# A change to a kernel

A Trainium2 kernel in raw Bass. Each change is traced through the code before it is run; then its result is given, and at the end why.

## The inputs

From the reference program:

~~~python
kernel_name = 'mk_lm_tower_d1_tok_ids1024_r4_56763c'
~~~

The reference program's inputs, by name, type and shape:

~~~text
x: int32 [8, 1024]
L0_tok_emb0: float32 [12500, 256]
L0_tok_emb1: float32 [12500, 64]
L0_tok_emb2: float32 [20000, 16]
L0_tok_emb3: float32 [5000, 4]
L0_tok_proj0: float32 [256, 256]
L0_tok_proj1: float32 [256, 64]
L0_tok_proj2: float32 [256, 16]
L0_tok_proj3: float32 [256, 4]
L0_attn_Wk: float32 [256, 256]
L0_attn_bk: float32 [256]
L0_attn_Wv: float32 [256, 256]
L0_attn_bv: float32 [256]
L0_attn_Wq: float32 [256, 256]
L0_attn_bq: float32 [256]
L0_attn_Wkp: float32 [256, 256]
L0_attn_bkp: float32 [256]
L0_attn_Wqp: float32 [256, 256]
L0_attn_bqp: float32 [256]
L0_attn_phase_scale: float32 [256]
L0_attn_ln_g: float32 [256]
L0_attn_ln_b: float32 [256]
L0_attn_Wo: float32 [256, 256]
L0_attn_bo: float32 [256]
L0_ffn_centroids: float32 [8, 256]
L0_ffn_ln_g: float32 [256]
L0_ffn_ln_b: float32 [256]
L0_ffn_w1: float32 [8, 256, 1024]
L0_ffn_b1: float32 [8, 1024]
L0_ffn_w2: float32 [8, 1024, 256]
L0_ffn_b2: float32 [8, 256]
~~~

## The kernel

This version passes the check below. Parts that the changes do not touch are left out, as marked.

~~~python
from collections import namedtuple
from contextlib import ExitStack
import math
import concourse.bass as bass
from concourse import mybir
F32 = mybir.dt.float32
BF16 = mybir.dt.bfloat16
I32 = mybir.dt.int32
F32R = mybir.dt.float32r
U32 = mybir.dt.uint32
ALU = mybir.AluOpType
ACT = mybir.ActivationFunctionType
AX = mybir.AxisListType
P = 128
D = 256
KC = D // P
SUBS = 4
MT = SUBS * P
CHUNK = 64
EPS = 1e-5
ROW = D + 4
NE = 8
CE = NE + D
STEPS = 11
BIG = -3.0e38
def tower(nc, t):
    T = t["tok"].shape[0] * t["tok"].shape[1]
    NT = T // P
    NM = T // MT
    V, W = t["table"].shape
    E, _, F = t["w1"].shape
    C = T // E
    FC = F // P
    CT_ = C // P
    WCH = [(a, min(P, W - a)) for a in range(0, W, P)]
    assert C % MT == 0 and C // MT == 2 and W <= 3 * P and E == NE
    h1_rows = nc.dram_tensor("h1_rows", (T, ROW), F32, kind="Internal").ap()
    ctx = ExitStack()
    with ctx:
        def sb(name, shape, dt=F32):
            return ctx.enter_context(nc.sbuf_tensor(name, shape, dt))
        def sem(name):
            return ctx.enter_context(nc.semaphore(name))
        banks = [ctx.enter_context(nc.psum_tensor(f"bank{i}", [P, 512], F32)) for i in range(8)]
# ... lines 45 to 47 left out
        row_of = sb("row_of", [P, NT], I32)
        ident = sb("ident", [P, P])
        ones = sb("ones", [P, P])
        mean_w = sb("mean_w", [P, P])
        ones16 = sb("ones16", [P, P], BF16)
# ... lines 53 to 68 left out
        BK, BV, BQ, BKP, BQP, PS, LG, LB, FG, FB, BO = range(11)
# ... lines 70 to 128 left out
        def sba(name, shape, dt=F32):
            return phase.enter_context(nc.sbuf_tensor(name, shape, dt))
# ... lines 131 to 173 left out
        names = """tok_loaded proj_loaded table_loaded wo_loaded woT_loaded keys_loaded wv_loaded consts vec_loaded prep_act prep_dve gained centred table_ready cent_ready out_ready mixed folded mean_psum bias_psum table_psum out_psum mix_psum kbias_psum query_psum key_psum row_ready
            eT_psum eT_ready h0_psum h0_stats h0_meanvar h0_steps h0_scales h0_plus xhat_ready r1_ready
            xT_psum xT_ready kqv_psum tanh_done turn_whole turn_frac turn_abs sin_ready cos_ready
            bound_ready mem_ready mr_cos mi_sin retrieved
            rT_psum r_stats r_meanvar r_steps r_scale wo_psum h1_ready h1_stats h1_meanvar row_steps row_scales
            score_step scores_saved pool_go dve_go pe_go
            cand_ready above_ready cnt_ready cnt_psum flag_ready inc_ready thr_ready thr_first
            masked_ready gteq_ready rank_psum place_steps place_of_ready taken_ready onehot_ready list_psum listf_ready list_ready
            nb_ready resb_ready nbT_psum nbT_ready w1hi_ready w1lo_ready nhi_ready nlo_ready mm1_psum gelu_done hhi_ready hlo_ready w2hi_ready w2lo_ready down_done mm2_psum final_done b2hi_ready b2neg_ready sel_init""".split()
        S = namedtuple("Sems", names)(*[sem(n) for n in names])
# ... lines 184 to 192 left out
        def run(stage, m, *which):
            if 0 <= m < NM:
                stage(m, *which)
        def later(m):
            return m if m > 0 else -1
        def embed_bank(m, s):
            return banks[(2, 6, 1, 7)[s]] if m == 0 else banks[2 + 4 * (s % 2)]
        def rT_bank(m, pair):
            return banks[2] if m == NM - 1 and pair else banks[1]
        def mix_bank(m, s):
            if m < NM - 2:
                return banks[7]
            return banks[(7, 2, 6, 5)[s]] if m == NM - 2 else banks[(3, 4, 0, 7)[s]]
        def each(stage, e, *which):
            if 0 <= e < E:
                stage(e, *which)
        LISTS = 4
        JS = NT // LISTS
        def wait_after(eng, s, v):
            if not isinstance(v, int) or v > 0:
                eng.wait_ge(s, v)
        def wait_down(eng, k, f):
            if k >= 0 and f < FC - 1:
                eng.wait_ge(S.down_done, (FC - 1) * k + f + 1)
            elif k >= 0:
                eng.wait_ge(S.mm2_psum, SUBS * (k + 1))
        @block.sync
        def _(sp):
# ... lines 221 to 228 left out
            def load_expert(e):
                b = e % 2
                wait_after(sp, S.w1lo_ready, KC * e)
                sp.dma_start(w1s[:, :, :], t["w1"][e].rearrange("(k p) f -> p k f", p=P)).then_inc(w1_loaded[b], 16)
                wait_after(sp, S.w2lo_ready, 4 * (e - 1))
                sp.dma_start(w2s[:, b, :, :], t["w2"][e].rearrange("(k p) f -> p k f", p=P)).then_inc(w2_loaded[b], 16)
                wait_after(sp, S.gelu_done, 2 * FC * (e - 1))
                sp.dma_start(b1s[:, b, :], t["b1"][e]).then_inc(b_loaded[b], 16)
                wait_after(sp, S.b2neg_ready, e - 1)
                sp.dma_start(b2s[:, b, :], t["b2"][e].partition_broadcast(2)).then_inc(b_loaded[b], 16)
            sp.wait_ge(e_rows[1][SUBS - 1], 16)
            load_expert(0)
            def store(m):
                dst = h1_rows[m * MT:(m + 1) * MT, :].rearrange("(s p) c -> p s c", p=P)
                sp.wait_ge(S.row_scales, m + 1)
                sp.dma_start(dst, hrow[:, m % 2, :, NE:NE + ROW]).then_inc(h_stored[m % 2], 16)
            for m in range(NM):
                store(m)
            for e in range(1, E):
# ... lines 248 to 252 left out
        def _(pl):
            def const(ins):
                constants[0] += 1
                ins.then_inc(S.consts, 1)
                return constants[0]
            const(pl.memset(ident[:, :], 0.0))
            const(pl.memset(later16[:, :], -1.0))
            const(pl.memset(resets[:, :], 1.0))
            const(pl.memset(ones[:, :], 1.0))
            const(pl.memset(mean_w[:, :], 1.0 / D))
            const(pl.memset(ones16[:, :], 1.0))
# ... lines 264 to 277 left out
            pl.wait_ge(S.consts, n)
            const(pl.affine_select(out=ident[:, :], in_=ident[:, :], compare_op=ALU.not_equal, fill=1.0,
                                   base=0, pattern=[[-1, P]], channel_multiplier=1))
            const(pl.affine_select(out=later16[:, :], in_=later16[:, :], compare_op=ALU.is_gt, fill=0.0,
                                   base=0, pattern=[[-1, P]], channel_multiplier=1))
            const(pl.memset(resets[:, 0:2 * MT:CHUNK], 0.0))
            def gather_rows(m, s):
                wait_after(pl, S.eT_psum, SUBS * (m - 2) + s + 1)
                pl.indirect_dma_start(erow[:, m % 2, s, 0:W], None, t["table"],
                                      bass.IndirectOffsetOnAxis(ap=row_of[:, m * SUBS + s:m * SUBS + s + 1], axis=0)
                                      ).then_inc(e_rows[m % 2][s], 16)
            def pw(out, in_):
                k = in_.shape[1]
                return pl.tensor_tensor(out, in_, neg_half[:, 0:k], ALU.pow)
            def embed_scales(m, pair):
                a = slice(2 * pair, 2 * pair + 2)
                g = slice(m * SUBS + 2 * pair, m * SUBS + 2 * pair + 2)
                pl.wait_ge(S.h0_meanvar, SUBS * m + 2 * pair + 2)
                base = [0]
                def link(ins):
                    _link(pl, S.h0_steps, 6 * m + 3 * pair, base, ins)
                link(pl.tensor_tensor(sc_e[:, 0, a], mv_e[:, a, 1], eps[:, 0:2], ALU.add))
                pl.tensor_tensor(sc_e[:, 2, a], mv_e[:, a, 0], minus1[:, 0:2], ALU.mult).then_inc(S.h0_steps, 1)
                base[0] += 1
                link(pw(sc_e[:, 1, a], sc_e[:, 0, a]))
                pl.tensor_tensor(shift[:, g], sc_e[:, 2, a], sc_e[:, 1, a], ALU.mult).then_inc(S.h0_scales, 1)
            def embed_plus(m, pair):
                a = slice(2 * pair, 2 * pair + 2)
                pl.tensor_tensor(sc_e[:, 3, a], sc_e[:, 1, a], plus1[:, 0:2], ALU.add).then_inc(S.h0_plus, 1)
            def retrieved_scale(m):
                pl.wait_ge(S.r_meanvar, SUBS * (m + 1))
                base = [0]
                _link(pl, S.r_steps, m, base,
                      pl.tensor_tensor(sc_r[:, m % 2, 0, :], mv_r[:, m % 2, :, 1], eps_r[:, :], ALU.add))
                pw(sc_r[:, m % 2, 1, :], sc_r[:, m % 2, 0, :]).then_inc(S.r_scale, 1)
# ... lines 313 to 320 left out
                def link(ins):
                    _link(pl, S.row_steps, 5 * m, base, ins)
                def count(ins):
                    ins.then_inc(S.row_steps, 1)
                    base[0] += 1
# ... lines 326 to 334 left out
            def save_scores(m):
                b = m % 2
                pl.wait_ge(S.row_scales, m + 1)
                pl.tensor_tensor(scaled[:, :, :], hrow[:, b, :, 0:NE],
                                 hrow[:, b, :, CE:CE + 1].broadcast_to([P, SUBS, E]), ALU.mult
                                 ).then_inc(S.score_step, 1)
                pl.wait_ge(S.score_step, m + 1)
                pl.tensor_tensor(scores[:, :, m * SUBS:(m + 1) * SUBS].rearrange("p e s -> p s e"), scaled[:, :, :],
                                 cent_b[:, :].unsqueeze(1).broadcast_to([P, SUBS, E]), ALU.add
                                 ).then_inc(S.scores_saved, 1)
# ... lines 345 to 351 left out
                def link(ins):
                    _link(pl, S.row_steps, 5 * m, base, ins)
# ... lines 354 to 371 left out
            for m in range(2):
                for s in range(SUBS):
                    gather_rows(m, s)
            for pair in range(2):
                embed_scales(0, pair)
                embed_plus(0, pair)
            for u in range(NM + 4):
                run(gather_rows, u + 1 if u > 0 else -1, 3)
                run(embed_scales, later(u), 1)
                run(embed_plus, later(u), 1)
                run(retrieved_scale, u - 2)
                run(gather_rows, u + 2, 0)
                if u - 3 == NM - 1:
                    last_scores(u - 3)
                else:
                    run(row_scalars, u - 3)
                    run(save_scores, u - 3)
# ... lines 389 to 392 left out
            def gather(e, kb, s):
                if kb == 0 and s == 0:
                    pl.wait_ge(S.list_ready, e + 1)
                wait_after(pl, S.final_done, SUBS * (2 * (e - 1) + kb) + s + 1 if e else 0)
                pl.sem_inc(S.pool_go, 1)
                which = bass.IndirectOffsetOnAxis(ap=lists[:, e % 3, kb * SUBS + s:kb * SUBS + s + 1], axis=0)
                pl.indirect_dma_start(grow[:, kb, s, :], None, h1_rows, which).then_inc(g_rows[kb][s], 16)
            def scatter(e, kb, s):
                pl.wait_ge(S.final_done, SUBS * (2 * e + kb) + s + 1)
                pl.sem_inc(S.pool_go, 1)
                to = bass.IndirectOffsetOnAxis(ap=lists[:, e % 3, kb * SUBS + s:kb * SUBS + s + 1], axis=0)
                pl.indirect_dma_start(t["out"], to, orow[:, kb, s, :], None).then_inc(o_stored[kb][s], 16)
            for b in range(2):
                pl.wait_ge(h_stored[b], 16 * (NM // 2))
            for x in range(-2, E):
                each(gather, x + 1, 0, 3)
# ... lines 409 to 424 left out
        def _(ac):
# ... lines 426 to 432 left out
            for dst, n in ((fb_bc, FB), (lnb_bc, LB), (bo_cols, BO)):
                for k in range(KC):
                    ac.activation(dst[:, k, :], ones[:, :], ACT.Copy, scale=vecs[:, n, k:k + 1]
                                  ).then_inc(S.prep_act, 1)
            def ev_eT(m, s):
                ac.wait_ge(S.eT_psum, SUBS * m + s + 1)
                wait_after(ac, S.h0_psum, SUBS * m + s - 1)
                nfull = 2 * P
                ac.activation(eT[:, s % 2, 0:nfull], banks[0][:, 0:nfull], ACT.Copy)
                ac.activation(eT[0:WCH[2][1], s % 2, nfull:nfull + P], banks[0][0:WCH[2][1], nfull:nfull + P],
                              ACT.Copy).then_inc(S.eT_ready, 1)
            def make_xhat(m, s):
                ac.wait_ge(S.h0_scales, 2 * m + s // 2 + 1)
                if s == 0:
                    wait_after(ac, S.xT_psum, 2 * (m - 1))
                ac.activation(xhat[:, m % 2, s, :], embed_bank(m, s)[:, NE:CE], ACT.Identity,
                              scale=sc_e[:, 1, s:s + 1], bias=shift[:, m * SUBS + s:m * SUBS + s + 1]
                              ).then_inc(S.xhat_ready, 1)
            def round_xT(m, k):
                ac.wait_ge(S.xT_psum, 2 * m + k + 1)
                if k == 0:
                    wait_after(ac, S.kqv_psum, 6 * m)
                ac.activation(xT[:, k, :], banks[3 + k][:, :], ACT.Copy).then_inc(S.xT_ready, 1)
            def tanhs(m, n):
                kq, c = n // 2, n % 2
                ac.wait_ge(S.kqv_psum, 6 * m + n + 1)
                wait_after(ac, S.turn_frac, 4 * (m - 1) + n + 1)
                ac.activation(tanh_[:, kq, c * MT:(c + 1) * MT], banks[(5, 3, 4, 5)[n]][:, :], ACT.Tanh,
                              bias=fbias[:, kq, c:c + 1]).then_inc(S.tanh_done, 1)
            def whole_turns(m, n):
                kq, c = n // 2, n % 2
                a = slice(c * MT, (c + 1) * MT)
                ac.wait_ge(S.tanh_done, 4 * m + n + 1)
                wait_after(ac, S.turn_frac, 4 * m + n - 1)
                ac.activation(turns[:, a], tanh_[:, kq, a], ACT.Copy, scale=turns_of[:, c:c + 1]
                              ).then_inc(S.turn_whole, 1)
            def sine(m, kq):
                if kq == 0:
                    wait_after(ac, S.bound_ready, 4 * m)
                else:
                    wait_after(ac, S.mi_sin, m)
                ac.wait_ge(S.turn_frac, 4 * m + 2 * kq + 2)
                ac.activation(sin_[:, kq, :], frac[:, kq, :], ACT.Sin, scale=2 * math.pi).then_inc(S.sin_ready, 1)
            def absolute(m, kq):
                ac.wait_ge(S.turn_frac, 4 * m + 2 * kq + 2)
                wait_after(ac, S.cos_ready, 2 * m + kq)
                ac.activation(fabs[:, :], frac[:, kq, :], ACT.Abs).then_inc(S.turn_abs, 1)
            def cosine(m, kq):
                if kq == 0:
                    wait_after(ac, S.bound_ready, 4 * m)
                else:
                    wait_after(ac, S.mr_cos, m)
                ac.wait_ge(S.turn_abs, 2 * m + kq + 1)
                ac.activation(cos_[:, kq, :], fabs[:, :], ACT.Sin, scale=-2 * math.pi,
                              bias=half_pi[:, 0:1]).then_inc(S.cos_ready, 1)
            for s in range(SUBS):
                ev_eT(0, s)
            for s in range(SUBS):
                make_xhat(0, s)
            for u in range(NM + 3):
                run(ev_eT, later(u), 0)
                run(tanhs, u - 2, 3)
# ... lines 495 to 515 left out
                run(cosine, u - 1, 0)
            ac.activation(minus_r[:, :], ones[0:2, :], ACT.Copy, scale=-1.0).then_inc(S.place_of_ready, 1)
            ac.wait_ge(S.scores_saved, NM)
            ac.activation(place_of[:, :, :], iota_i[:, :].unsqueeze(2).broadcast_to([P, P, NT]), ACT.Copy
                          ).then_inc(S.place_of_ready, 1)
            def round_w1(e, c):
                if c == 0:
                    ac.wait_ge(w1_loaded[e % 2], 16 * (e // 2 + 1))
                    wait_after(ac, S.mm1_psum, 2 * FC * (e - 1))
                ac.activation(w1hi[:, e % 2, c, :], w1s[:, c, :], ACT.Copy).then_inc(S.w1hi_ready, 1)
            def round_w2(e, p):
                a = slice(2 * p, 2 * p + 2)
                if p == 0:
                    ac.wait_ge(w2_loaded[e % 2], 16 * (e // 2 + 1))
                wait_down(ac, 2 * e - 1, 2 * p + 1)
                ac.activation(w2hi[:, a, :], w2s[:, e % 2, a, :], ACT.Copy).then_inc(S.w2hi_ready, 1)
            def round_b2(e):
                ac.wait_ge(b_loaded[e % 2], 32 * (e // 2 + 1))
                wait_after(ac, S.b2neg_ready, e)
                ac.activation(b2hi[:, :], b2s[:, e % 2, :], ACT.Copy).then_inc(S.b2hi_ready, 1)
            def prepare_sum(e, kb, s):
                ac.wait_ge(g_rows[kb][s], 16 * (e + 1))
                wait_after(ac, S.final_done, SUBS * (2 * (e - 1) + kb) + s + 1 if e else 0)
                ac.activation(resb[:, kb, s, 0:D], grow[:, kb, s, 0:D], ACT.Identity, scale=grow[:, kb, s, D + 2:D + 3],
                              bias=grow[:, kb, s, D + 3:D + 4]).then_inc(S.resb_ready, 1)
            def normalise(e, kb, s):
                k = 2 * e + kb
                ac.wait_ge(g_rows[kb][s], 16 * (e + 1))
                if s == 0:
                    wait_after(ac, S.nbT_psum, KC * k)
                ac.activation(nb[:, s, :], grow[:, kb, s, 0:D], ACT.Identity, scale=grow[:, kb, s, D:D + 1],
                              bias=grow[:, kb, s, D + 1:D + 2]).then_inc(S.nb_ready, 1)
            def evac_nbT(e, kb, c):
                k = 2 * e + kb
                ac.wait_ge(S.nbT_psum, KC * k + c + 1)
                wait_after(ac, S.nlo_ready, KC * (k - 1) + c + 1)
                ac.activation(nbT[:, c, :], banks[6][:, :], ACT.Identity, scale=vecs[:, FG, c:c + 1],
                              bias=vecs[:, FB, c:c + 1]).then_inc(S.nbT_ready, 1)
            def round_nbT(e, kb, c):
                k = 2 * e + kb
                ac.wait_ge(S.nbT_ready, KC * k + c + 1)
                if c == 0:
                    wait_after(ac, S.mm1_psum, FC * k)
                ac.activation(nhi[:, c, :], nbT[:, c, :], ACT.Copy).then_inc(S.nhi_ready, 1)
            def gelu(e, kb, f):
                g = FC * (2 * e + kb) + f
                if kb == 0 and f == 0:
                    ac.wait_ge(b_loaded[e % 2], 32 * (e // 2 + 1))
                ac.wait_ge(S.mm1_psum, g + 1)
                wait_after(ac, S.hlo_ready, g - 1)
                ac.activation(hf[:, f % 2, :], banks[f % 2][:, :], ACT.Gelu_apprx_tanh, bias=b1s[:, e % 2, f:f + 1]
                              ).then_inc(S.gelu_done, 1)
            def round_h(e, kb, f):
                k = 2 * e + kb
                ac.wait_ge(S.gelu_done, FC * k + f + 1)
                wait_down(ac, k - 1, f)
                ac.activation(hhi[:, f, :], hf[:, f % 2, :], ACT.Copy).then_inc(S.hhi_ready, 1)
# ... lines 573 to 637 left out
        def _(ve):
            pc = [0]
            def prep(ins):
                pc[0] += 1
                ins.then_inc(S.prep_dve, 1)
                ve.wait_ge(S.prep_dve, pc[0])
            ve.wait_ge(S.tok_loaded, 16)
            rows = V - 1
            def rl(ins, n):
                ins.then_inc(S.row_ready, 1)
                ve.wait_ge(S.row_ready, n)
# ... lines 649 to 654 left out
            def gain_centroids():
                ve.wait_ge(S.vec_loaded, 32)
                for k in range(KC):
                    ve.tensor_scalar(gcent[:, k, :], centT[:, k, :], vecs[:, FG, k:k + 1], None, ALU.mult
                                     ).then_inc(S.gained, 1)
            def scale_projection():
                ve.wait_ge(S.proj_loaded, 16 * len(WCH))
                for k, (a, n) in enumerate(WCH):
                    ve.tensor_scalar(proj[0:n, k, NE:CE], proj[0:n, k, NE:CE], math.sqrt(D), None, ALU.mult
                                     ).then_inc(S.table_ready, 1)
            def centre_centroids():
                ve.wait_ge(S.gained, KC)
                ve.wait_ge(S.mean_psum, 1)
                for k in range(KC):
                    ve.tensor_tensor(centp[:, k, :], gcent[:, k, :], banks[3][:, 0:E], ALU.subtract
                                     ).then_inc(S.centred, 1)
            def keep_bias():
                ve.wait_ge(S.bias_psum, 1)
                ve.tensor_copy(cent_b[:, :], banks[5][:, 0:E]).then_inc(S.cent_ready, 1)
            def score_columns():
                ve.wait_ge(S.table_psum, 1)
                for k, (a, n) in enumerate(WCH):
                    ve.tensor_scalar(proj[0:n, k, 0:NE], banks[7][0:n, k * E:(k + 1) * E], math.sqrt(D), None, ALU.mult
                                     ).then_inc(S.table_ready, 1)
            def out_columns():
                ve.wait_ge(S.woT_loaded, 32)
                ve.wait_ge(S.out_psum, 1)
                for k in range(KC):
                    ve.tensor_copy(woT[:, k, 0:NE], banks[4][:, k * E:(k + 1) * E]).then_inc(S.out_ready, 1)
                ve.tensor_copy(bo8[:, :], banks[4][:, KC * E:(KC + 1) * E]).then_inc(S.out_ready, 1)
                ve.wait_ge(S.out_ready, KC + 1)
                for k in range(KC):
                    ve.tensor_scalar(gwo[:, k, :], woT[:, k, :], vecs[:, LG, k:k + 1], None, ALU.mult
                                     ).then_inc(S.out_ready, 1)
            def fold_mix():
                ve.wait_ge(S.mix_psum, 1)
                ve.wait_ge(S.out_ready, 2 * KC + 1)
                for k in range(KC):
                    ve.tensor_tensor(wout[:, k, :], gwo[:, k, :], banks[5][:, 0:CE], ALU.subtract).then_inc(S.mixed, 1)
                ve.wait_ge(S.mix_psum, 2)
                ve.tensor_tensor(crow[:, NE:CE], bo_bc[:, :], banks[3][:, NE:CE], ALU.add).then_inc(S.mixed, 1)
                ve.tensor_tensor(crow[:, 0:NE], bo8[:, :], banks[3][:, 0:NE], ALU.add).then_inc(S.mixed, 1)
                ve.wait_ge(S.mixed, KC + 2)
# ... lines 698 to 711 left out
            def search_constants():
# ... lines 713 to 722 left out
                prep(ve.tensor_scalar(flips[:, 1:2].bitcast(I32), flips[:, 1:2].bitcast(I32), (1 << 31) - 1, None,
                                      ALU.bitwise_xor))
            def stats(m, pair, stat_sem, mv_sem, src, st, mv):
                for s in (2 * pair, 2 * pair + 1):
                    ve.bn_stats(st[:, s, :], src(s)).then_inc(stat_sem, 1)
                ve.wait_ge(stat_sem, SUBS * m + 2 * pair + 2)
                ve.sem_inc(S.dve_go, 1)
                for s in (2 * pair, 2 * pair + 1):
                    ve.bn_aggr(mv[:, s, :], st[:, s, :]).then_inc(mv_sem, 1)
            def embed_stats(m, pair):
                ve.wait_ge(S.h0_psum, SUBS * m + 2 * pair + 2)
                stats(m, pair, S.h0_stats, S.h0_meanvar, lambda s: embed_bank(m, s)[:, NE:CE], st_e, mv_e)
            def residual(m, s):
                ve.wait_ge(S.h0_plus, 2 * m + s // 2 + 1)
                ve.wait_ge(S.xhat_ready, SUBS * m + s + 1)
                wait_after(ve, S.h1_ready, SUBS * (m - 3) + s + 1)
                ve.scalar_tensor_tensor(r1[:, m % 3, s, :], embed_bank(m, s)[:, 0:CE], sc_e[:, 3, s:s + 1],
                                        crow[:, :], ALU.mult, ALU.add).then_inc(S.r1_ready, 1)
            def fraction(m, n):
                kq, c = n // 2, n % 2
                a = slice(c * MT, (c + 1) * MT)
                wait_after(ve, S.sin_ready, 2 * (m - 1) + kq + 1)
                wait_after(ve, S.turn_abs, 2 * (m - 1) + kq + 1)
                ve.wait_ge(S.turn_whole, 4 * m + n + 1)
                ve.scalar_tensor_tensor(frac[:, kq, a], tanh_[:, kq, a], turns_of[:, c:c + 1], turns[:, a],
                                        ALU.mult, ALU.subtract).then_inc(S.turn_frac, 1)
            def bind(m, c, n):
                a = slice(c * MT, (c + 1) * MT)
                ve.wait_ge((S.cos_ready, S.sin_ready)[n], 2 * m + 1)
                ve.wait_ge(S.kqv_psum, 6 * m + 5 + c)
                ve.scalar_tensor_tensor(bound[:, n, a], banks[3 + c][:, :], vecs[:, BV, c:c + 1], (cos_, sin_)[n][:, 0, a],
                                        ALU.add, ALU.mult).then_inc(S.bound_ready, 1)
            def sum_chunks(m, n):
                ve.wait_ge(S.bound_ready, 4 * m + 3 + n)
                ve.tensor_tensor_scan(mem[:, n, :], resets[:, :], bound[:, n, :], 0.0, ALU.mult, ALU.add
                                      ).then_inc(S.mem_ready, 1)
            def real_part(m):
                ve.wait_ge(S.mem_ready, 2 * m + 1)
                ve.wait_ge(S.cos_ready, 2 * m + 2)
                wait_after(ve, S.retrieved, m)
                ve.tensor_tensor(part[:, 0, :], mem[:, 0, :], cos_[:, 1, :], ALU.mult).then_inc(S.mr_cos, 1)
            def imag_part(m):
                ve.wait_ge(S.mem_ready, 2 * m + 2)
                ve.wait_ge(S.sin_ready, 2 * m + 2)
                ve.tensor_tensor(part[:, 1, :], mem[:, 1, :], sin_[:, 1, :], ALU.mult).then_inc(S.mi_sin, 1)
            def retrieve(m):
                ve.wait_ge(S.mr_cos, m + 1)
                ve.wait_ge(S.mi_sin, m + 1)
                if m >= 2:
                    ve.wait_ge(S.wo_psum, SUBS * (m - 1))
                    ve.wait_ge(S.rT_psum, 2 * (m - 1))
                ve.tensor_tensor(ret[:, m % 2, :, :].rearrange("p k m -> p (k m)"), part[:, 0, :], part[:, 1, :], ALU.add
                                 ).then_inc(S.retrieved, 1)
            def retrieved_stats(m, pair):
                ve.wait_ge(S.rT_psum, 2 * m + pair + 1)
                stats(m, pair, S.r_stats, S.r_meanvar, lambda s: rT_bank(m, pair)[:, (s % 2) * D:(s % 2 + 1) * D], st_r,
                      mv_r[:, m % 2])
            def mix_residual(m, s):
                ve.wait_ge(S.r_scale, m + 1)
                ve.wait_ge(S.r1_ready, SUBS * m + s + 1)
                if m >= 2:
                    ve.wait_ge(h_stored[m % 2], 16 * (m // 2))
                    ve.wait_ge(S.scores_saved, m - 1)
                ve.wait_ge(S.wo_psum, SUBS * m + s + 1)
                ve.scalar_tensor_tensor(hrow[:, m % 2, s, 0:CE], mix_bank(m, s)[:, 0:CE], sc_r[:, m % 2, 1, s:s + 1],
                                        r1[:, m % 3, s, :], ALU.mult, ALU.add).then_inc(S.h1_ready, 1)
            def mixed_stats(m, pair):
                ve.wait_ge(S.h1_ready, SUBS * m + 2 * pair + 2)
                stats(m, pair, S.h1_stats, S.h1_meanvar, lambda s: hrow[:, m % 2, s, NE:CE], st_h, mv_h[:, m % 2])
            gain_centroids()
            centre_centroids()
# ... lines 794 to 804 left out
            residual(0, 3)
            for u in range(NM + 4):
                run(residual, later(u - 1), 1)
                run(fraction, u - 2, 1)
# ... lines 809 to 834 left out
            def begin_search(q):
                ve.wait_ge(S.taken_ready, q) if q else ve.wait_ge(S.scores_saved, NM)
                src = scores[:, q, :]
                ve.scalar_tensor_tensor(masked[:, :], taken[:, :], BIG, src, ALU.mult, ALU.add
                                        ).then_inc(S.masked_ready, 1)
                ve.wait_ge(S.masked_ready, q + 1)
            def count_above(q, v):
                n = 3 if v == 0 else 7
                if v:
                    ve.tensor_scalar(cand[:, :], steps[:, v, :], thr[:, 0:1], None, ALU.bitwise_xor
                                     ).then_inc(S.cand_ready, 1)
                    ve.wait_ge(S.cand_ready, (STEPS - 1) * q + v)
                c = first[:, :] if v == 0 else cand[:, :].bitcast(F32)
                ve.tensor_tensor(above[:, 0:n, :], masked[:, :].unsqueeze(1).broadcast_to([P, n, NT]),
                                 c.unsqueeze(2).broadcast_to([P, n, NT]), ALU.is_ge).then_inc(S.above_ready, 1)
                ve.wait_ge(S.above_ready, STEPS * q + v + 1)
                with nc.allow_low_precision(reason="counts up to NT are exact in bfloat16"):
                    ve.tensor_reduce(cnt[:, 0:n], above[:, 0:n, :], AX.X, ALU.add).then_inc(S.cnt_ready, 1)
            def take_digit(q, v):
                ve.wait_ge(S.cnt_psum, STEPS * q + v + 1)
                if v == 0:
# ... lines 856 to 864 left out
                    ve.tensor_tensor(thr[:, :], thr[:, :], inc[:, 2:3], ALU.bitwise_xor).then_inc(S.thr_ready, 1)
                else:
                    ve.tensor_scalar(flag[:, :], banks[7][:, 0:7], C - 0.5, None, ALU.is_ge, ALU.add,
                                     accum_out=digit[:, 0:1]).then_inc(S.flag_ready, 1)
# ... lines 869 to 874 left out
            def mark(q):
                T_ = thr[:, 0:1].bitcast(F32)
                ve.tensor_scalar(gteq[:, 0, :], masked[:, :], T_, None, ALU.is_gt).then_inc(S.gteq_ready, 1)
                ve.tensor_scalar(gteq[:, 1, :], masked[:, :], T_, None, ALU.is_equal).then_inc(S.gteq_ready, 1)
            def place_tokens(q):
                base = [0]
                def link(ins):
                    _link(ve, S.place_steps, 14 * q, base, ins)
# ... lines 883 to 897 left out
                def link(ins):
                    _link(ve, S.place_steps, 14 * q, base, ins)
# ... lines 900 to 908 left out
            def one_hot(q, j):
                a = slice(j * JS, (j + 1) * JS)
                ve.tensor_tensor(onehot[:, :, a], place_of[:, :, a], slot_hi16[:, a].unsqueeze(1).broadcast_to([P, P, JS]),
                                 ALU.is_equal).then_inc(S.onehot_ready, 1)
            def write_list(q):
                ve.wait_ge(S.list_psum, q + 1)
                ve.tensor_copy(listf[:, :], banks[7][:, 64:64 + 2 * CT_]).then_inc(S.listf_ready, 1)
                ve.wait_ge(S.listf_ready, q + 1)
                if q >= 3:
                    for b in range(2):
                        for s in range(SUBS):
                            ve.wait_ge(o_stored[b][s], 16 * (q - 2))
                ve.scalar_tensor_tensor(lists[:, q % 3, :], listf[:, CT_:], float(P), listf[:, 0:CT_], ALU.mult, ALU.add
                                        ).then_inc(S.list_ready, 1)
            def low_w1(e, c):
                ve.wait_ge(S.w1hi_ready, KC * e + c + 1)
                wait_after(ve, S.mm1_psum, 2 * FC * (e - 1))
                ve.tensor_tensor(w1lo[:, e % 2, c, :], w1s[:, c, :], w1hi[:, e % 2, c, :], ALU.subtract
                                 ).then_inc(S.w1lo_ready, 1)
            def low_w2(e, p):
                a = slice(2 * p, 2 * p + 2)
                ve.wait_ge(S.w2hi_ready, 4 * e + p + 1)
                wait_down(ve, 2 * e - 1, 2 * p + 1)
                ve.tensor_tensor(w2lo[:, a, :], w2s[:, e % 2, a, :], w2hi[:, a, :], ALU.subtract
                                 ).then_inc(S.w2lo_ready, 1)
            def low_b2(e):
                ve.wait_ge(S.b2hi_ready, e + 1)
                wait_after(ve, S.mm2_psum, 2 * SUBS * (e - 1))
                ve.scalar_tensor_tensor(b2neg[:, e % 2, :], b2hi[:, :].bitcast(F32), part_f[0:2, 0:1], b2s[:, e % 2, :],
                                        ALU.mult, ALU.subtract).then_inc(S.b2neg_ready, 1)
            def low_nbT(e, kb, c):
                ve.wait_ge(S.nhi_ready, KC * (2 * e + kb) + c + 1)
                ve.tensor_tensor(nlo[:, c, :], nbT[:, c, :], nhi[:, c, :], ALU.subtract).then_inc(S.nlo_ready, 1)
            def low_h(e, kb, f):
                ve.wait_ge(S.hhi_ready, FC * (2 * e + kb) + f + 1)
                ve.tensor_tensor(hlo[:, f, :], hf[:, f % 2, :], hhi[:, f, :], ALU.subtract).then_inc(S.hlo_ready, 1)
            def finish(e, kb, s):
                n = SUBS * (2 * e + kb) + s + 1
                ve.wait_ge(S.mm2_psum, n)
                ve.wait_ge(S.resb_ready, n)
                if e:
                    ve.wait_ge(o_stored[kb][s], 16 * e)
                ve.tensor_tensor(orow[:, kb, s, :], banks[2 + s][:, 0:D], resb[:, kb, s, 0:D], ALU.add
                                 ).then_inc(S.final_done, 1)
            for x in range(-3, E):
                each(low_h, x, 1, 4)
                each(low_h, x, 1, 5)
                each(low_w2, x + 1, 0)
                each(take_digit, x + 2, 1)
                each(count_above, x + 2, 2)
                each(low_w1, x + 1, 1)
                each(take_digit, x + 2, 2)
                each(low_h, x, 1, 6)
                each(count_above, x + 2, 3)
                each(low_b2, x + 1)
                each(low_h, x, 1, 7)
                each(low_nbT, x + 1, 0, 0)
                each(take_digit, x + 2, 3)
                each(low_nbT, x + 1, 0, 1)
                each(count_above, x + 2, 4)
                each(finish, x, 1, 0)
                each(finish, x, 1, 1)
                each(take_digit, x + 2, 4)
                each(finish, x, 1, 2)
                each(count_above, x + 2, 5)
                each(finish, x, 1, 3)
                each(low_h, x + 1, 0, 0)
                each(low_h, x + 1, 0, 1)
                each(take_digit, x + 2, 5)
                each(low_w2, x + 1, 1)
                each(count_above, x + 2, 6)
                each(low_h, x + 1, 0, 2)
                each(take_digit, x + 2, 6)
                each(count_above, x + 2, 7)
                each(low_h, x + 1, 0, 3)
                each(take_digit, x + 2, 7)
                each(count_above, x + 2, 8)
                each(low_w2, x + 1, 2)
                each(low_h, x + 1, 0, 4)
                each(take_digit, x + 2, 8)
                each(low_w2, x + 1, 3)
                each(count_above, x + 2, 9)
                each(low_h, x + 1, 0, 5)
                each(take_digit, x + 2, 9)
                each(low_h, x + 1, 0, 6)
                each(count_above, x + 2, 10)
                each(low_h, x + 1, 0, 7)
                each(low_nbT, x + 1, 1, 0)
                each(low_nbT, x + 1, 1, 1)
                each(take_digit, x + 2, 10)
                each(mark, x + 2)
                each(finish, x + 1, 0, 0)
                each(finish, x + 1, 0, 1)
                each(finish, x + 1, 0, 2)
                each(finish, x + 1, 0, 3)
                each(place_tokens, x + 2)
                each(low_h, x + 1, 1, 0)
                each(spread_slots, x + 2)
                each(one_hot, x + 2, 0)
                each(one_hot, x + 2, 1)
                each(one_hot, x + 2, 2)
                each(low_h, x + 1, 1, 1)
                each(begin_search, x + 3)
                each(one_hot, x + 2, 3)
                each(low_w1, x + 2, 0)
                each(low_h, x + 1, 1, 2)
                each(count_above, x + 3, 0)
                each(write_list, x + 2)
                each(low_h, x + 1, 1, 3)
                each(take_digit, x + 3, 0)
                each(count_above, x + 3, 1)
        @block.tensor
        def _(pe):
            mm = pe.matmul
            def fold_centre():
                pe.wait_ge(S.gained, KC)
                for c in range(KC):
                    x = mm(banks[3][:, 0:E], mean_w[:, :], gcent[:, c, :], start=(c == 0), stop=(c == KC - 1))
                x.then_inc(S.mean_psum, 1)
                pe.wait_ge(S.prep_act, 2 * 3)
                for c in range(KC):
                    x = mm(banks[5][:, 0:E], fb_bc[:, c, :], centT[:, c, :], start=(c == 0), stop=(c == KC - 1))
                x.then_inc(S.bias_psum, 1)
            def fold_table():
                pe.wait_ge(S.table_loaded, 16)
                pe.wait_ge(S.centred, KC)
                for k, (a, n) in enumerate(WCH):
                    for c in range(KC):
                        x = mm(banks[7][0:n, k * E:(k + 1) * E], projn[:, c, a:a + n], centp[:, c, :],
                               start=(c == 0), stop=(c == KC - 1))
                x.then_inc(S.table_psum, 1)
            def fold_out():
                pe.wait_ge(S.wo_loaded, 16)
                for k in range(KC):
                    for c in range(KC):
                        mm(banks[4][:, k * E:(k + 1) * E], wo[:, c, k * P:(k + 1) * P], centp[:, c, :],
                           start=(c == 0), stop=(c == KC - 1))
                for c in range(KC):
                    x = mm(banks[4][:, KC * E:(KC + 1) * E], bo_cols[:, c, :], centp[:, c, :], start=(c == 0),
                           stop=(c == KC - 1))
                x.then_inc(S.out_psum, 1)
            def fold_mix():
                pe.wait_ge(S.cent_ready, 1)
                pe.wait_ge(S.out_ready, 2 * KC + 1)
                for c in range(KC):
                    x = mm(banks[5][:, 0:CE], mean_w[:, :], gwo[:, c, :], start=(c == 0), stop=(c == KC - 1))
                x.then_inc(S.mix_psum, 1)
                for c in range(KC):
                    x = mm(banks[3][:, 0:CE], lnb_bc[:, c, :], woT[:, c, :], start=(c == 0), stop=(c == KC - 1))
                x.then_inc(S.mix_psum, 1)
            def fold_product(bank, wa, wpT, done):
                for k in range(KC):
                    for c in range(KC):
                        x = mm(bank[:, k * D:(k + 1) * D], wa[:, c, k * P:(k + 1) * P], wpT[:, c, :],
                               start=(c == 0), stop=(c == KC - 1))
                x.then_inc(done, 1)
            def fold_keys():
                pe.wait_ge(S.keys_loaded, 16 * 4)
                pe.wait_ge(S.mixed, KC + 2)
                for n, (wpT, bias) in enumerate(((wkpT, BK), (wqpT, BQ))):
                    for k in range(KC):
                        for c in range(KC):
                            x = mm(banks[3][:, 2 * n + k:2 * n + k + 1], wpT[:, c, k * P:(k + 1) * P],
                                   vecs[:, bias, c:c + 1], start=(c == 0), stop=(c == KC - 1))
                x.then_inc(S.kbias_psum, 1)
                fold_product(banks[4], wq, wqpT, S.query_psum)
                fold_product(banks[5], wk, wkpT, S.key_psum)
            def embed_T(m, s):
                pe.wait_ge(e_rows[m % 2][s], 16 * (m // 2 + 1))
                wait_after(pe, S.eT_ready, SUBS * m + s)
                for k, (a, n) in enumerate(WCH):
                    x = pe.transpose(banks[0][0:n, k * P:(k + 1) * P], erow[:, m % 2, s, a:a + n], ident[:, :])
                x.then_inc(S.eT_psum, 1)
            def embed_project(m, s):
                pe.wait_ge(S.eT_ready, SUBS * m + s + 1)
                if m == 0:
                    pe.wait_ge(S.table_ready, 2 * len(WCH))
                else:
                    pe.wait_ge(S.xhat_ready, SUBS * m + s - 1)
                    pe.wait_ge(S.r1_ready, SUBS * m + s - 1)
                for k, (a, n) in enumerate(WCH):
                    x = mm(embed_bank(m, s)[:, 0:CE], eT[0:n, s % 2, k * P:(k + 1) * P], proj[0:n, k, :],
                           start=(k == 0), stop=(k == len(WCH) - 1))
                x.then_inc(S.h0_psum, 1)
            def turn(dst_bank, src, k):
                for s in range(SUBS):
                    x = pe.transpose(banks[dst_bank][:, s * P:(s + 1) * P], src[:, s, k * P:(k + 1) * P], ident[:, :])
                return x
            def memory_T(m, k):
                pe.wait_ge(S.xhat_ready, SUBS * (m + 1))
                if m == 0:
                    pe.wait_ge(S.folded, 1 + 2 * KC + KC * k)
                else:
                    pe.wait_ge(S.bound_ready, 4 * (m - 1) + 2 * k + 2)
                turn(3 + k, xhat[:, m % 2], k).then_inc(S.xT_psum, 1)
            def project_kqv(m, n):
                w, c = n // 2, n % 2
                bank = banks[(5, 3, 4, 5, 3, 4)[n]]
                if n == 0 and m == 0:
                    pe.wait_ge(S.folded, 1 + 4 * KC)
                    pe.wait_ge(S.wv_loaded, 16)
                if n == 0:
                    pe.wait_ge(S.xT_ready, 2 * m + 2)
                    wait_after(pe, S.tanh_done, 4 * m)
                if n >= 3:
                    pe.wait_ge(S.tanh_done, 4 * m + n - 2)
                for k in range(KC):
                    x = mm(bank[:, :], wkqv[:, w, k, c * P:(c + 1) * P], xT[:, k, :], start=(k == 0), stop=(k == KC - 1))
                x.then_inc(S.kqv_psum, 1)
            def retrieved_T(m, pair):
                pe.wait_ge(S.retrieved, m + 1)
                wait_after(pe, S.r_meanvar, SUBS * m + 2 * pair)
                for s in (2 * pair, 2 * pair + 1):
                    for k in range(KC):
                        x = pe.transpose(rT_bank(m, pair)[:, (s % 2) * D + k * P:(s % 2) * D + (k + 1) * P],
                                         ret[:, m % 2, k, s * P:(s + 1) * P], ident[:, :])
                x.then_inc(S.rT_psum, 1)
            def mix_out(m, s):
                pe.wait_ge(S.retrieved, m + 1)
                if m < NM - 2 or (m, s) == (NM - 2, 0):
                    wait_after(pe, S.h1_ready, SUBS * m + s)
                elif m == NM - 2:
                    pe.wait_ge(S.r1_ready, SUBS * NM)
                    pe.wait_ge(S.tanh_done, 4 * NM)
                else:
                    pe.wait_ge(S.h1_ready, SUBS * m - 3)
                    pe.wait_ge(S.bound_ready, 4 * NM)
                for k in range(KC):
                    x = mm(mix_bank(m, s)[:, 0:CE], ret[:, m % 2, k, s * P:(s + 1) * P], wout[:, k, :],
                           start=(k == 0), stop=(k == KC - 1))
                x.then_inc(S.wo_psum, 1)
            pe.wait_ge(S.consts, constants[0])
            fold_centre()
            fold_table()
            embed_T(0, 0)
            fold_out()
            embed_T(0, 1)
            embed_project(0, 0)
            embed_T(0, 2)
            embed_project(0, 1)
            embed_T(0, 3)
            embed_project(0, 2)
            fold_mix()
            embed_project(0, 3)
            fold_keys()
            for u in range(NM + 4):
                run(retrieved_T, u - 3, 0)
                run(embed_project, later(u - 1), 3)
                run(mix_out, u - 4, 3)
                run(retrieved_T, u - 3, 1)
                run(project_kqv, u - 2, 4)
                run(embed_T, later(u), 0)
                run(project_kqv, u - 2, 5)
                run(embed_T, later(u), 1)
                run(mix_out, u - 3, 0)
                run(memory_T, u - 1, 0)
                run(embed_project, later(u), 0)
                run(memory_T, u - 1, 1)
                run(embed_project, later(u), 1)
                run(embed_T, later(u), 2)
                run(project_kqv, u - 1, 0)
                run(embed_T, later(u), 3)
                run(project_kqv, u - 1, 1)
                run(project_kqv, u - 1, 2)
                run(mix_out, u - 3, 1)
                run(project_kqv, u - 1, 3)
                run(mix_out, u - 3, 2)
                run(embed_project, later(u), 2)
            def count_round(q, v):
                n = 3 if v == 0 else 7
                pe.wait_ge(S.cnt_ready, STEPS * q + v + 1)
                if v == 0:
                    wait_after(pe, S.listf_ready, q)
                mm(banks[7][:, 0:n], ones16[:, :], cnt[:, 0:n], start=True, stop=True).then_inc(S.cnt_psum, 1)
            def rank_round(q):
                pe.wait_ge(S.gteq_ready, 2 * q + 2)
                g = gteq[:, :, :].rearrange("p g n -> p (g n)")
                mm(banks[7][:, 128:128 + 2 * NT], later16[:, :], g, start=True, stop=True)
                mm(banks[7][:, 128 + 2 * NT:128 + 4 * NT], ones16[:, :], g, start=True, stop=True
                   ).then_inc(S.rank_psum, 1)
            def list_piece(q, i):
                pe.wait_ge(S.onehot_ready, LISTS * q + i + 1)
                for j in range(i * JS, (i + 1) * JS):
                    x = mm(banks[7][:, 64:64 + 2 * CT_], onehot[:, :, j], tokhot[:, j, :],
                           start=(j == 0), stop=(j == NT - 1))
                if i == LISTS - 1:
                    x.then_inc(S.list_psum, 1)
            def ffn_T(e, kb, c):
                k = 2 * e + kb
                pe.wait_ge(S.nb_ready, SUBS * (k + 1))
                wait_after(pe, S.nbT_ready, KC * k + c)
                turn(6, nb, c).then_inc(S.nbT_psum, 1)
            def up(e, kb, f):
                k, b = 2 * e + kb, e % 2
                n = FC * k + f
                if f == 0:
                    pe.wait_ge(S.w1lo_ready, KC * (e + 1))
                    pe.wait_ge(S.nhi_ready, KC * (k + 1))
                wait_after(pe, S.gelu_done, n - 1)
                for w, rows in ((w1hi, nhi), (w1lo, nhi), (w1hi, nlo)):
                    if f == 0 and rows is nlo:
                        pe.wait_ge(S.nlo_ready, KC * (k + 1))
                    for c in range(KC):
                        x = mm(banks[f % 2][:, :], w[:, b, c, f * P:(f + 1) * P], rows[:, c, :],
                               start=(w is w1hi and rows is nhi and c == 0), stop=(rows is nlo and c == KC - 1))
                x.then_inc(S.mm1_psum, 1)
            def down(e, kb, f):
                k = 2 * e + kb
                pe.wait_ge(S.hlo_ready, FC * k + f + 1)
                if f % 2 == 0:
                    pe.wait_ge(S.w2lo_ready, 4 * e + f // 2 + 1)
                for s in range(SUBS):
                    a = slice(s * P, (s + 1) * P)
                    if f == 0:
                        pe.wait_ge(S.b2neg_ready, e + 1)
                        wait_after(pe, S.final_done, SUBS * (k - 1) + s + 1)
                        mm(banks[2 + s][:, 0:D], minus_r[:, :], b2neg[:, e % 2, :], start=True, stop=False)
                    for n, (h, w) in enumerate(((hhi, w2hi), (hhi, w2lo), (hlo, w2hi))):
                        x = mm(banks[2 + s][:, 0:D], h[:, f, a], w[:, f, :], start=False,
                               stop=(f == FC - 1 and n == 2))
                    if f == FC - 1:
                        x.then_inc(S.mm2_psum, 1)
                if f < FC - 1:
                    x.then_inc(S.down_done, 1)
            for x in range(-2, E):
                each(count_round, x + 1, 8)
                each(down, x, 0, 3)
                each(ffn_T, x, 1, 1)
                each(up, x, 0, 7)
                each(count_round, x + 1, 9)
                each(down, x, 0, 4)
                each(down, x, 0, 5)
                each(down, x, 0, 6)
                each(count_round, x + 1, 10)
                each(down, x, 0, 7)
                each(up, x, 1, 0)
                each(rank_round, x + 1)
                each(up, x, 1, 1)
                each(up, x, 1, 2)
                each(up, x, 1, 3)
                each(down, x, 1, 0)
                each(up, x, 1, 4)
                each(list_piece, x + 1, 0)
                each(list_piece, x + 1, 1)
                each(list_piece, x + 1, 2)
                each(list_piece, x + 1, 3)
                each(up, x, 1, 5)
                each(count_round, x + 2, 0)
                each(down, x, 1, 1)
                each(up, x, 1, 6)
                each(up, x, 1, 7)
                each(count_round, x + 2, 1)
                each(down, x, 1, 2)
                each(down, x, 1, 3)
                each(count_round, x + 2, 2)
                each(down, x, 1, 4)
                each(ffn_T, x + 1, 0, 0)
                each(down, x, 1, 5)
                each(ffn_T, x + 1, 0, 1)
                each(count_round, x + 2, 3)
                each(down, x, 1, 6)
                each(down, x, 1, 7)
                each(up, x + 1, 0, 0)
                each(count_round, x + 2, 4)
                each(up, x + 1, 0, 1)
                each(up, x + 1, 0, 2)
                each(up, x + 1, 0, 3)
                each(count_round, x + 2, 5)
                each(down, x + 1, 0, 0)
                each(down, x + 1, 0, 1)
                each(count_round, x + 2, 6)
                each(up, x + 1, 0, 4)
                each(up, x + 1, 0, 5)
                each(count_round, x + 2, 7)
                each(down, x + 1, 0, 2)
                each(up, x + 1, 0, 6)
                each(ffn_T, x + 1, 1, 0)
def _link(eng, sm, before, count, ins):
    count[0] += 1
    ins.then_inc(sm, 1)
    eng.wait_ge(sm, before + count[0])
def kernel(**inputs):
    import numpy as np
    import concourse.bacc as bacc
    from concourse.bass_utils import run_bass_kernel_spmd as run
    g = {k: np.asarray(v) for k, v in inputs.items()}
    def flat(a):
        return np.ascontiguousarray(a)
    x = g["x"]
    T = x.size
    embs = [g[f"L0_tok_emb{i}"] for i in range(4)]
    width = sum(e.shape[1] for e in embs)
    table = np.zeros((sum(e.shape[0] for e in embs) + 1, width), np.float32)
    r = c = 0
    for e in embs:
        table[r:r + e.shape[0], c:c + e.shape[1]] = e
        r, c = r + e.shape[0], c + e.shape[1]
    def vec(a):
        return flat(a.reshape(-1, P).T)
    a = {
        "tok": flat(x.reshape(T // P, P).T),
        "table": table,
        "proj": flat(np.concatenate([g[f"L0_tok_proj{i}"] for i in range(4)], axis=1)),
        "wo": flat(g["L0_attn_Wo"]),
        "projT": flat(np.concatenate([g[f"L0_tok_proj{i}"].T for i in range(4)], axis=0)),
        "wk": flat(g["L0_attn_Wk"]), "wq": flat(g["L0_attn_Wq"]),
        "wkpT": flat(g["L0_attn_Wkp"].T), "wqpT": flat(g["L0_attn_Wqp"].T),
        "wvT": flat(g["L0_attn_Wv"].T), "woT": flat(g["L0_attn_Wo"].T),
        "bo": flat(g["L0_attn_bo"]),
        "vecs": flat(np.stack([vec(g["L0_" + n]) for n in (
            "attn_bk", "attn_bv", "attn_bq", "attn_bkp", "attn_bqp", "attn_phase_scale",
            "attn_ln_g", "attn_ln_b", "ffn_ln_g", "ffn_ln_b", "attn_bo")], axis=1)),
        "centT": flat(g["L0_ffn_centroids"].T),
        "w1": flat(g["L0_ffn_w1"]), "w2": flat(g["L0_ffn_w2"]),
        "b1": flat(g["L0_ffn_b1"].reshape(g["L0_ffn_b1"].shape[0], -1, P).transpose(0, 2, 1)),
        "b2": flat(g["L0_ffn_b2"]),
    }
    nc = bacc.Bacc("TRN2", target_bir_lowering=False, num_devices=1)
    t = {n: nc.dram_tensor(f"in_{n}", v.shape, mybir.dt.from_np(v.dtype), kind="ExternalInput").ap()
         for n, v in a.items()}
    t["out"] = nc.dram_tensor("out_rows", (T, D), F32, kind="ExternalOutput").ap()
    tower(nc, t)
    res = run(nc, [{f"in_{n}": v for n, v in a.items()}], core_ids=[0])
    return res.results[0]["out_rows"].reshape(*x.shape, D)
~~~

## The check

Each version is built for the chip and then run in the instruction-level simulator with its race detector on. The run must end, and the outputs must be finite and agree with the reference within bounds. A version can fail by a data race, a semaphore race, a deadlock, NaN or inf, wrong values, a read of memory that it has not written, or a refusal by the build. The simulator fills memory that was never written with NaN and refuses most reads of bytes that still belong to an earlier tile. The race detector takes semaphore waits and drains, with what follows from them, as order. Queue order serves between TensorE's matmuls and transposes, except in the row-tile case below; on another engine it does not order a compute instruction's write after an earlier compute instruction's read, whatever the distance. It also counts as data races, when nothing orders them, two engines on one PSUM bank and 32-partition quadrant, reads included; two matmuls from different row tiles of one tiling mode into one bank and quadrant; and two Pool instructions in which different Q7 cores both read or both write the same 16 partitions, the cores being counted from each operand's start partition. A wait on an engine's compute instruction covers its earlier compute instructions. Most reads of SBUF or PSUM bytes last written under another tensor's name are refused, padding included.

## Change 1, to the kernel above

~~~diff
--- before.py
+++ after.py
@@ -1115,7 +1115,12 @@
                 for k in range(KC):
                     x = mm(bank[:, :], wkqv[:, w, k, c * P:(c + 1) * P], xT[:, k, :], start=(k == 0), stop=(k == KC - 1))
                 x.then_inc(S.kqv_psum, 1)
+            def turn_ones(n):
+                for _ in range(n):
+                    pe.transpose(banks[0][:, 3 * P:4 * P], ones[:, :], ident[:, :])
             def retrieved_T(m, pair):
+                if (m, pair) == (NM - 1, 0):
+                    turn_ones(40)
                 pe.wait_ge(S.retrieved, m + 1)
                 wait_after(pe, S.r_meanvar, SUBS * m + 2 * pair)
                 for s in (2 * pair, 2 * pair + 1):
@@ -1176,17 +1181,25 @@
                 run(embed_project, later(u), 2)
             def count_round(q, v):
                 n = 3 if v == 0 else 7
+                if q == 0:
+                    turn_ones(12 if v else 30)
+                elif q == 1 and v < 3:
+                    turn_ones(12)
                 pe.wait_ge(S.cnt_ready, STEPS * q + v + 1)
                 if v == 0:
                     wait_after(pe, S.listf_ready, q)
                 mm(banks[7][:, 0:n], ones16[:, :], cnt[:, 0:n], start=True, stop=True).then_inc(S.cnt_psum, 1)
             def rank_round(q):
+                if q == 0:
+                    turn_ones(4)
                 pe.wait_ge(S.gteq_ready, 2 * q + 2)
                 g = gteq[:, :, :].rearrange("p g n -> p (g n)")
                 mm(banks[7][:, 128:128 + 2 * NT], later16[:, :], g, start=True, stop=True)
                 mm(banks[7][:, 128 + 2 * NT:128 + 4 * NT], ones16[:, :], g, start=True, stop=True
                    ).then_inc(S.rank_psum, 1)
             def list_piece(q, i):
+                if (q, i) == (0, 0):
+                    turn_ones(40)
                 pe.wait_ge(S.onehot_ready, LISTS * q + i + 1)
                 for j in range(i * JS, (i + 1) * JS):
                     x = mm(banks[7][:, 64:64 + 2 * CT_], onehot[:, :, j], tokhot[:, j, :],
@@ -1195,12 +1208,16 @@
                     x.then_inc(S.list_psum, 1)
             def ffn_T(e, kb, c):
                 k = 2 * e + kb
+                if k == 0:
+                    turn_ones((14, 4)[c])
                 pe.wait_ge(S.nb_ready, SUBS * (k + 1))
                 wait_after(pe, S.nbT_ready, KC * k + c)
                 turn(6, nb, c).then_inc(S.nbT_psum, 1)
             def up(e, kb, f):
                 k, b = 2 * e + kb, e % 2
                 n = FC * k + f
+                if n == 0:
+                    turn_ones(8)
                 if f == 0:
                     pe.wait_ge(S.w1lo_ready, KC * (e + 1))
                     pe.wait_ge(S.nhi_ready, KC * (k + 1))
~~~

### Trace

1. The diff, in order.
 - New helper `turn_ones(n)`: n TensorE transposes of `ones` through `ident` into `banks[0][:, 384:512]`. It has no wait and no increment.
 - `retrieved_T(NM - 1, 0)`: 40 of them before its waits.
 - `count_round`: 30 for q=0 v=0, 12 for q=0 v=1..10, and 12 for q=1 v=0..2, all before the `cnt_ready` wait.
 - `rank_round(0)`: 4. `list_piece(0, 0)`: 40.
 - `ffn_T(0, 0, c)`: 14 and 4. `up(0, 0, 0)`: 8.
 - No semaphore, SBUF tensor or PSUM tensor is added.

2. Sizes. `assert C % MT == 0 and C // MT == 2` gives C=1024. With E=8, T=8192, NT=64 and NM=16.

3. Operand legality. `ones` and `ident` are `[P, P]` F32 in SBUF and the output is 128 fp32 columns, bytes 1536 to 2047 of bank 0, so it stays inside one 2 KiB bank. In and out are both fp32. Both operands are written on Pool under `const(...)`, and TensorE runs `pe.wait_ge(S.consts, constants[0])` before everything else. Both are allocated by `sb` at the outer level, so they remain live in every phase. The bytes are written before they are read; this closes.

4. Every user of bank 0 in the printed lines:
 - `embed_T` writes it (columns 0:384) and ScalarE `ev_eT` reads it.
 - `mix_bank(15, 2)` is `banks[(3, 4, 0, 7)[2]]`, which is bank 0. TensorE `mix_out(15, 2)` writes columns 0:264 and VectorE `mix_residual(15, 2)` reads them.
 - `up` writes `banks[f % 2]` for even f and ScalarE `gelu` reads it.
 No reader uses columns 384:512 before `up`, so no value is lost there. Disjoint columns do not settle the matter, though: the Trainium skill's PSUM page says that a TensorE write and another engine's read on the same bank and quadrant collide even at different columns. Each call therefore has to be ordered after the last reader of bank 0.

5. `retrieved_T(15, 0)`, with its 40 transposes. It is called with u-3=15, at u=18. Could `ev_eT(15, 3)` still be reading bank 0? At u=16 the queue ran `embed_project(15, 3)`, because `later(u - 1)` is 15. That call waits `eT_ready >= 4*15 + 3 + 1 = 64`, which is the increment of the last `ev_eT`'s second activation, and the wait covers the first activation too. Bank 0's next user is `mix_out(15, 0..2)` on TensorE itself, later in u=18, and s=2 is the first of those to touch bank 0. The transposes and that matmul are on one engine with full-array tiles, so queue order serves. Closed by the wait for 64.

6. `count_round(0, 0)`, with its 30 transposes. The FFN loop starts at x=-2. In that trip `count_round(x + 1, ...)`, `rank_round(x + 1)`, `list_piece(x + 1, ...)`, `down(x, ...)` and `up(x, ...)` are all out of range. The first call in range is `each(count_round, x + 2, 0)`, which is q=0, v=0. The TensorE work directly before it is the end of the tower loop:
 - u=18: `mix_out(15, 0)`, `mix_out(15, 1)`, `mix_out(15, 2)`, with the last into bank 0.
 - u=19: `retrieved_T(16, ...)` is out of range, `mix_out(15, 3)` goes into bank 7, and nothing else is in range.

7. Does a TensorE wait between `mix_out(15, 2)` and the 30 transposes cover the VectorE read of bank 0? The read is `mix_residual(15, 2)`: it waits `ve.wait_ge(S.wo_psum, SUBS * m + s + 1)` = 63, reads `mix_bank(m, s)[:, 0:CE]` and increments `h1_ready` to 63. It can only start after `mix_out(15, 2)` finishes. The waits of `mix_out(15, 3)`, taken from its else branch, are:
 - `retrieved >= 16`, from an earlier VectorE instruction;
 - `h1_ready >= 4*15 - 3 = 57`, which is `mix_residual(14, 0)`;
 - `bound_ready >= 64`, from `bind` of m=15, which precedes `retrieve(15)`.
 None reaches `h1_ready` 63. In `count_round` the added line `turn_ones(12 if v else 30)` stands before `pe.wait_ge(S.cnt_ready, ...)`, so that wait comes too late for it.

8. Would the `cnt_ready` wait have covered the read? `cnt_ready` 1 follows `begin_search(0)`, which waits `scores_saved >= 16`, and that follows the row statistics of `hrow` for m=15. It is thus after `h1_ready` 64. The added transposes are the only bank 0 writes issued after `mix_out(15, 2)` and ahead of that wait. After `mix_out(15, 2)`, TensorE has two short matmuls for s=3 and then 30 transposes into bank 0, while VectorE takes s=0, 1, 2, 3 of that tile in turn. The VectorE order lies in omitted lines, but no such order can put the read before `wo_psum` 63 or make TensorE wait for it. The pair is unordered on all 128 partitions of bank 0.

9. `count_round(0, v)` for v>=1 follows the `cnt_ready` wait of v=0, so step 8 orders all bank 0 reads before it. `up(0, 0, 0)`, the first writer that `gelu` reads, is issued at x=-1.

10. The rest at x=-1. `rank_round(0)`, `list_piece(0, 0)`, `count_round(1, 0..2)` and `ffn_T(0, 0, 0..1)` all stand before `each(up, x + 1, 0, 0)` in that trip. `up`'s own 8 transposes precede its first matmul, whose start flag overwrites its output. No `gelu` is active at any of them. `count_round(1, 3)` and later add nothing. These close.

11. Could the extra work stall anything? The helper waits on nothing and increments nothing, so semaphore counts are unchanged and no cycle arises.

12. Weighing. One fault stands: the transposes of `count_round(0, 0)` into bank 0 are not ordered with `mix_residual(15, 2)`'s read of it. The missing order holds on every schedule, so a race detector should report a PSUM bank conflict there. Values would otherwise be intact. The forecast is a data race.

Verdict before the run: it fails with a data race (chance of passing: 4 in 100).

### Result

The version failed with a data race.

~~~text
PsumBankConflict: PSUM bank conflict (core 0): DVE READ(bank0) and the earlier PE WRITE(bank0) both use PSUM bank 0, partitions 0-31, and nothing orders them: the earlier instruction is PE instruction #1051 and engine DVE is only synchronized with PE instructions through #1034.
Prior Instruction I-10179 :  PE Matmult out=[dt.float32@bank0_set+384:[[512, 128], [1, 128]]] in=[dt.float32@ident_set:[[128, 128], [1, 128]], dt.float32@ones_set:[[128, 128], [1, 128]]] start_tensor_calc=True stop_tensor_calc=True is_transpose=True tile_size=(128, 128) tile_position=(0, 0) 
Current Instruction I-6213 : DVE TensorScalarPtr wait:S[wo_psum]>=63 out=[dt.float32@hrow_set+1608:[[2144, 128], [1, 264]]] in=[dt.float32@bank0_set:[[512, 128], [1, 264]], dt.float32@sc_r_set+14:[[16, 128], [1, 1]], dt.float32@r1_set+528:[[3168, 128], [1, 264]]] op0=AluOpType.mult reverse0=False op1=AluOpType.add reverse1=False apply_transpose=False is_tensor_scalar_addr=False is_scalar_tensor_tensor=True is_tensor_tensor_scan=False negate_second_output=False  update:S[h1_ready]++1
~~~

## Trying a fix

Steps 7 and 8 found this. PE #1051, I-10179, is a transpose of count_round(0, 0) into bank 0; I-6213, waiting wo_psum>=63, is mix_residual(15, 2). TensorE needs that read's h1_ready increment before the transposes; 64 is the semaphore's last count.

~~~diff
--- before.py
+++ after.py
@@ -1183,4 +1183,6 @@
                 n = 3 if v == 0 else 7
                 if q == 0:
+                    if v == 0:
+                        pe.wait_ge(S.h1_ready, SUBS * NM)
                     turn_ones(12 if v else 30)
                 elif q == 1 and v < 3:
~~~

The wait for h1_ready 64 orders every VectorE read of bank 0 in the tower before the 30 transposes. It cannot deadlock: mix_out(15, 3), whose result the last increment needs, is already issued. No later increment of h1_ready exists, so the wait brings no semaphore race. The other added calls stay ordered by steps 5, 9 and 10. What remains is a conflict hidden in omitted lines, which seems unlikely. Chance of passing: 93 in 100.

The patched version passed the check.

The run confirms that the wait for `h1_ready` 64 orders the bank 0 read before the 30 transposes; the patched version was not run on a chip. It cures the fault and keeps every transpose. 63 would do if the left-out lines call the residuals of that tile in the order of `s`: 64 also waits for `mix_residual(15, 3)`, which reads bank 7. It gives up the transposes' overlap with the last residual reads. That 64 is the last count assumes that the left-out lines call each residual once.

## Why change 1 failed

The rule is the bank rule of the check: two engines on one PSUM bank and 32-partition quadrant need an order, whatever columns they use. In the passing kernel the wait for `cnt_ready` stood ahead of the TensorE work of `count_round(0, 0)`, and no bank 0 write was issued between `mix_out(15, 2)` and that wait.

A chip could be harmed: the Trainium skill's PSUM page measures `PSUM_COLLISION` and wrong read data for a TensorE write beside a VectorE read in one bank and quadrant, even at disjoint columns. Not run.

The trace in hindsight. The forecast was right. Step 7 decided it and holds: none of the waits of `mix_out(15, 3)` reaches the read, and the `cnt_ready` wait is placed after the transposes. Steps 8 and 9 lean on left-out lines for the claim that `cnt_ready` 1 lies after every residual read; the verdict does not need it. The result confirms that disjoint columns do not excuse the pair, the point raised in step 4. Step 5's ordering of the 40 transposes in `retrieved_T(15, 0)` is backed by the patched version, which keeps them in bank 0 and passed.

To carry over. When filler TensorE writes are added ahead of a wait, check for each call that every other-engine access, read or write, to the same PSUM bank and quadrant is ordered with it, by a TensorE wait already issued for the earlier ones and by the other engine's wait for the later ones, whatever columns the filler uses. Work through the special-case bank choices of the last tiles, such as `mix_bank`, when doing so.
